# A change to a kernel

A Trainium2 kernel in Tile for eight cores. Each change is traced through the code before it is run; then its result is given, and at the end why.

## The inputs

From the reference program:

~~~python
kernel_name = 'mk_macaron_d1_jaxref_r4_ecf8da'
~~~

The reference program's inputs, by name, type and shape, before any split over the cores:

~~~text
L0_attn_x: bfloat16 [2, 1024, 512]
L0_attn_w_q: bfloat16 [512, 512]
L0_attn_w_k: bfloat16 [512, 512]
L0_attn_w_v: bfloat16 [512, 512]
L0_attn_w_o: bfloat16 [512, 512]
L0_ffn_weight: bfloat16 [512, 512]
L0_ffn_bias: bfloat16 [512]
L0_ffn_ln_gamma: bfloat16 [512]
L0_ffn_ln_beta: bfloat16 [512]
~~~

## The kernel

This version passes the check below. Parts that the changes do not touch are left out, as marked.

~~~python
import numpy as np
import ml_dtypes
import concourse.bass as bass
import concourse.tile as tile
from concourse import mybir
from concourse.libnrt import ArmIdentity
from concourse.kernels.custom_comms.operand import get_peer_info
BF = mybir.dt.bfloat16
F32 = mybir.dt.float32
I16 = mybir.dt.int16
I32 = mybir.dt.int32
AF = mybir.ActivationFunctionType
AL = mybir.AluOpType
AX = mybir.AxisListType
ET = mybir.EngineType
SHIFT = 35.0
L_LO = 1e-25
L_HI = 1e33
LN_EPS = 1e-5
EPS_LL = 1e-10 / (1.0 + 1e-5)
HALF_LL = 0.5 * (1.0 + 1e-5) ** -0.5
SLOT = (0, 2, 1, 3)
SCALE = float(1.0 / np.sqrt(32.0))
def input_shard_spec():
    heads = (("core_b", "hbm"), None)
    return {
        "L0_attn_x": ("core_a", None, None),
        "L0_attn_w_q": heads,
        "L0_attn_w_k": heads,
        "L0_attn_w_v": heads,
    }
def _constants():
    ident = np.eye(128, dtype=np.float32)
# ... lines 34 to 43 left out
    cos = np.tile(np.cos(emb).T, (4, 1))
    sin = np.tile(np.sin(emb).T, (4, 1))
# ... lines 46 to 50 left out
_BY = {}
# ... lines 52 to 54 left out
def _peer(arm, r):
    dst = _BY[arm.logical - arm.logical % 8 + r].pa
    return get_peer_info(arm.pa, dst)
def kernel(tc, ins, outs):
# ... lines 59 to 64 left out
    with (
        tc.sbuf_pool(name="cpool", bufs=1) as cp,
        tc.sbuf_pool(name="wpool", bufs=1) as wp,
        tc.sbuf_pool(name="stat", bufs=4) as sp,
        tc.sbuf_pool(name="work", bufs=3) as wk,
        tc.sbuf_pool(name="probs", bufs=4) as pb,
        tc.psum_pool(name="psum", bufs=2) as pp,
    ):
        gat = [cp.tile([128, 4, 4, 128], BF, name=f"gat{t}") for t in range(2)]
        PW = [128, 64, 64]
        crecv = [cp.tile([128, 4, PW[p]], BF, name=f"crecv{p}") for p in range(3)]
        yrecv = [cp.tile([PW[p], 8, 512], BF, name=f"yrecv{p}") for p in range(3)]
        frecv = cp.tile([1, 8, 16], F32, name="frecv")
        crecv_x = cp.tile([128, 4, 256], BF, name="crecv_x")
        yrecv_x = cp.tile([128, 8, 2, 512], BF, name="yrecv_x")
        pid = nc.sync.partition_id()
        with tc.collective(
            replica_groups=[list(range(8))],
            shared_outs=[b[:] for b in (*gat, *crecv, *yrecv, frecv, crecv_x, yrecv_x)],
            sems=16,
        ) as cc:
            g_sem, c_sem, y_sem = cc.sems[0:2], cc.sems[2:5], (cc.sems[5:7], cc.sems[7:9], cc.sems[9:11])
            f_sem, cx_sem, yx_sem, g2_sem = cc.sems[11], cc.sems[12], cc.sems[13:15], cc.sems[15]
            def group_send(jobs, with_flag=False):
                total, ftotal = {}, set()
                for arm in tc.SwitchCoreId([ET.Pool], n=128):
                    me = arm.logical % 8
                    g, j = me // 4 * 4, me % 4
                    order = (j ^ 2, j ^ 3, j ^ 1, j) if SLOT[j] < 2 else (j ^ 1, j, j ^ 2, j ^ 3)
                    for k, (dst_of, src_of, recvs) in enumerate(jobs):
                        for r in order:
                            info = _peer(arm, g + r)
                            sem = next(sem for sem, senders, _ in recvs if j in senders)
                            cc.remote_dma(
                                dst_of(j), src_of(r), remote_sem=sem,
                                pid=info.peer_pid, routing_id=info.peer_routing_id,
                                dma_engine_mask=info.peer_dma_mask,
                            )
                        for q, (_, senders, _) in enumerate(recvs):
                            inc = sum(
                                bin(_peer(_BY[arm.logical - me + g + x], me).peer_dma_mask).count("1") for x in senders
                            )
                            total.setdefault((k, q), set()).add(inc)
                    if with_flag:
                        finc = 0
                        for r in range(8):
                            info = _peer(arm, r)
                            cc.remote_dma(
                                frecv[:, me, :], flag[:], remote_sem=f_sem, pid=info.peer_pid,
                                routing_id=info.peer_routing_id, dma_engine_mask=info.peer_dma_mask,
                            )
                            finc += bin(_peer(_BY[arm.logical - me + r], me).peer_dma_mask).count("1")
                        ftotal.add(finc)
                for k, (_, _, recvs) in enumerate(jobs):
                    for q, (sem, _, bufs) in enumerate(recvs):
                        assert len(total[k, q]) == 1, total
                        cc.wait_inc(sem, total[k, q].pop(), acquire=bufs, expected_ns=2200)
                if with_flag:
                    assert len(ftotal) == 1, ftotal
                    cc.wait_inc(f_sem, ftotal.pop(), acquire=[frecv[:]], expected_ns=2200)
            region = tc.manual_schedule(engines={ET.PE, ET.Activation, ET.DVE})
            region.__enter__()
            wf = wp.tile([128, 4, 512], BF, name="wf")
            wv_ = ins["L0_ffn_weight"].rearrange("(o p) f -> p o f", p=128)
            cst = cp.tile([128, 256], BF, name="cst")
# ... lines 130 to 133 left out
            xs = cp.tile([128, 2, 512], BF, name="xs")
            j = pid % 4
            nc.sync.dma_start(out=xs[:, 0, :], in_=x_d[bass.ds((j % 2) * 256 + (j // 2) * 128, 128), :])
            nc.sync.dma_start(out=xs[0:64, 1, :], in_=x_d[bass.ds(j * 64 + 512, 64), :])
            nc.sync.dma_start(out=xs[64:128, 1, :], in_=x_d[bass.ds(j * 64 + 768, 64), :])
            gb = cp.tile([8, 128], BF, name="gb")
            nc.sync.dma_start(out=gb[0:4, :], in_=ins["L0_ffn_ln_gamma"].rearrange("(a p) -> a p", p=128))
            nc.sync.dma_start(out=gb[4:8, :], in_=ins["L0_ffn_ln_beta"].rearrange("(a p) -> a p", p=128))
            brow0 = cp.tile([1, 512], BF, name="brow0")
            nc.sync.dma_start(out=brow0[:], in_=ins["L0_ffn_bias"].rearrange("(a p) -> a p", a=1))
            wqkv = wp.tile([128, 3, 512], BF, name="wqkv")
            for i, n in enumerate(("L0_attn_w_k", "L0_attn_w_q", "L0_attn_w_v")):
                nc.sync.dma_start(out=wqkv[:, i, :], in_=ins[n][:, :])
            trig = cp.tile([128, 2, 1024], F32, name="trig")
            tv = trig_d[:, :].rearrange("p (a t) -> p a t", a=2)
            for c in range(2):
                nc.sync.dma_start(out=trig[:, :, 512 * c : 512 * c + 512], in_=tv[:, :, 512 * c : 512 * c + 512])
            wo = wp.tile([128, 4, 512], BF, name="wo")
            nc.sync.dma_start(out=wo[:], in_=ins["L0_attn_w_o"].rearrange("(o p) f -> p o f", p=128))
            ident = cst[:, 0:128]
            rot = cst[:, 128:256]
            ones_f = cp.tile([128, 128], F32, name="ones_f")
            nc.vector.memset(ones_f[:], 1.0)
            ones_b = cp.tile([128, 128], BF, name="ones_b")
            nc.vector.memset(ones_b[:], 1.0)
            warm = cp.tile([128, 512], BF, name="warm_rhs")
            nc.vector.memset(warm[:], 0.0)
            eps_ll = cp.tile([128, 1], F32, name="eps_ll")
            nc.vector.memset(eps_ll[:], EPS_LL)
            eps_ln = cp.tile([128, 1], F32, name="eps_ln")
            nc.vector.memset(eps_ln[:], LN_EPS)
            nshift = cp.tile([128, 1], F32, name="nshift")
            nc.vector.memset(nshift[:], -SHIFT)
            mrow = cp.tile([128, 2, 128], BF, name="mrow")
# ... lines 168 to 170 left out
            vaug = cp.tile([128, 8, 4, 33], BF, name="vaug")
            nc.gpsimd.memset(vaug[:, :, :, 32:33], 1.0)
            def moments(src):
                n = src.shape[0]
                st = sp.tile([n, 6], F32, name="st", tag=f"st{n}")
                mv = sp.tile([n, 2], F32, name="mv", tag=f"mv{n}")
                nc.vector.bn_stats(st[:], src)
                nc.vector.bn_aggr(mv[:], st[:])
                return mv
            def rstd(mv, eps):
                n = mv.shape[0]
                rs = sp.tile([n, 1], F32, name="rs", tag=f"rs{n}")
                lnv = sp.tile([n, 1], F32, name="lnv", tag=f"lnv{n}")
                nc.scalar.activation(lnv[:], mv[:, 1:2], AF.Ln, bias=eps[0:n])
                nc.scalar.activation(rs[:], lnv[:], AF.Exp, scale=-0.5)
                return rs
            def ln_stats(src, eps):
                mv = moments(src)
                return mv, rstd(mv, eps)
            def dummy(n, where=None):
                if where is None:
                    where = pp.tile([128, 512], F32, name="warm", tag="big")[:]
                for _ in range(n):
                    nc.tensor.matmul(where, ones_b[:], warm[:], start=True, stop=True)
            def normed(src, mv, rs, tag):
                n = src.shape[0]
                xn = wk.tile([n, 512], BF, name="xn", tag=f"{tag}{n}", bufs=2)
                nc.vector.tensor_scalar(
                    out=xn[:], in0=src, scalar1=mv[:, 0:1], scalar2=rs[:], op0=AL.subtract, op1=AL.mult
                )
                return xn
            def transposed(xn, tag="m"):
                n = xn.shape[0]
                ps = pp.tile([128, 4, n], BF, name="t_ps", tag=tag)
                for ft in range(4):
                    nc.tensor.transpose(ps[:, ft, :], xn[:, ft * 128 : ft * 128 + 128], ident[0:n, 0:n])
                return ps
            def parts(xn, split, tag="m"):
                n = xn.shape[0]
                out = []
                for a, b in ((0, split), (split, 4)):
                    ps = pp.tile([128, b - a, n], BF, name="t_ps", tag=tag)
                    for ft in range(a, b):
                        nc.tensor.transpose(ps[:, ft - a, :], xn[:, ft * 128 : ft * 128 + 128], ident[0:n, 0:n])
                    out.append(ps)
                return out
            def normed_parts(src, mv, rs, split, tag):
                n = src.shape[0]
                xn = wk.tile([n, 512], BF, name="xn", tag=f"{tag}{n}", bufs=2)
                for c in (slice(0, 128 * split), slice(128 * split, 512)):
                    nc.vector.tensor_scalar(
                        out=xn[:, c], in0=src[:, c], scalar1=mv[:, 0:1], scalar2=rs[:], op0=AL.subtract, op1=AL.mult
                    )
                return xn
            brow = cp.tile([1, 512], BF, name="brow")
            nc.gpsimd.tensor_scalar(out=brow[:], in0=brow0[:], scalar1=0.5, scalar2=None, op0=AL.mult)
            asum = cp.tile([128, 3], F32, name="asum")
            junk = [wk.tile([128, 1024], BF, name=f"junk{i}", tag=f"junk{i}", bufs=1) for i in range(2)]
            wt_ps = []
            def w_transposes(os_):
                for o in os_:
                    for ft in range(4):
                        nc.tensor.transpose(
                            wt_ps[ft // 2][:, ft % 2, o * 128 : o * 128 + 128],
                            wf[:, o, ft * 128 : ft * 128 + 128], ident,
                        )
            def xt_evac(xt_ps):
                xt = wk.tile([128, 4, 128], BF, name="xt", tag="xt", bufs=2)
                for ft in range(4):
                    nc.scalar.activation(
                        xt[:, ft, :], xt_ps[:, ft, :], AF.Identity, scale=gcol[:, ft : ft + 1],
                        bias=gcol[:, 4 + ft : 5 + ft],
                    )
                return xt
            def ffn1(t, xt):
                for ft in range(4):
                    nc.tensor.matmul(ys[t][:], xt[:, ft, :], wt[:, ft, :], start=False, stop=(ft == 3))
            wti = wp.tile([128, 4, 512], I16, name="wti")
            wt = wp.tile([128, 4, 512], BF, name="wt")
            wT = wp.tile([128, 3, 4, 128], BF, name="wT")
            wR = wp.tile([128, 2, 4, 128], BF, name="wR")
            x1 = cp.tile([128, 2, 512], BF, name="x1")
            xn2t = [cp.tile([128, 4, 128], BF, name=f"xn2t{t}") for t in range(2)]
            g_job = [
                (lambda s: gat[0][:, SLOT[s]], lambda r: xn2t[0][:],
                 [(g_sem[0], (0, 2), [gat[0][:, 0:2]]), (g2_sem, (1, 3), [gat[0][:, 2:4]])]),
                (lambda s: gat[1][:, s], lambda r: xn2t[1][:], [(g_sem[1], range(4), [gat[1][:]])]),
            ]
            def rotated(i):
                src = wT[:, i].rearrange("p f (h a k) -> p (f h) a k", a=2, k=16)
                dst = wR[:, i].rearrange("p f (h a k) -> p (f h) a k", a=2, k=16)
                nc.vector.tensor_scalar(
                    out=dst[:, :, 0, :], in0=src[:, :, 1, :], scalar1=-1.0, scalar2=None, op0=AL.mult
                )
                nc.vector.tensor_copy(dst[:, :, 1, :], src[:, :, 0, :])
            ys = [pp.tile([128, 512], F32, name="y", tag="o") for _ in range(2)]
            spare = ys[1][:]
            dummy(7, spare)
            wt_ps += [pp.tile([128, 2, 512], BF, name="wt_ps", tag="big") for _ in range(2)]
            nc.scalar.activation(
# ... lines 271 to 278 left out
            tot = pp.tile([128, 4], F32, name="tot", tag="m")
            nc.tensor.matmul(tot[:, 0:3], ones_f[:], asum[:], start=True, stop=True)
            w_transposes((2, 3))
            winv = cp.tile([128, 3], F32, name="winv")
# ... lines 283 to 288 left out
            gb_ps = pp.tile([128, 8], BF, name="gb_ps", tag="m")
            nc.tensor.transpose(gb_ps[:], gb[:], cst[0:8, 0:8])
            nc.tensor.matmul(ys[0][:], ident, xs[:, 0, :], start=True, stop=False)
            gcol = cp.tile([128, 8], F32, name="gcol")
# ... lines 293 to 305 left out
            def clip(ft):
                nc.vector.tensor_scalar(
                    out=wt[:, ft, :], in0=wti[:, ft, :], scalar1=-1.0, scalar2=1.0, op0=AL.max, op1=AL.min
                )
            xt = wk.tile([128, 4, 128], BF, name="xt", tag="xt", bufs=2)
# ... lines 311 to 317 left out
            for ft in range(2, 4):
                nc.vector.tensor_scalar(
                    out=xt[:, ft, :], in0=xt_ps[1][:, ft - 2, :], scalar1=gcol[:, ft : ft + 1],
                    scalar2=gcol[:, 4 + ft : 5 + ft], op0=AL.mult, op1=AL.add,
                )
            clip(2)
            clip(3)
            dummy(1, spare)
            for ft in range(4):
                nc.tensor.matmul(ys[0][:], xt[:, ft, :], wt[:, ft, :], start=False, stop=(ft == 3))
            w_ps = [transposed(wqkv[:, i, :], "big") for i in range(2)]
            mv1 = moments(xs[:, 1, :])
            rs1 = rstd(mv1, eps_ll)
            mv2 = moments(ys[0][:])
            xn = normed(xs[:, 1, :], mv1, rs1, "xn")
            nc.scalar.copy(wT[:, 0], w_ps[0][:])
            rs2 = rstd(mv2, eps_ln)
            xn2 = normed_parts(ys[0][:], mv2, rs2, 3, "xn2")
            xt_ps = transposed(xn, "big")
            xt = wk.tile([128, 4, 128], BF, name="xt", tag="xt", bufs=2)
            def xt_part(fts):
                for ft in fts:
                    nc.scalar.activation(
                        xt[:, ft, :], xt_ps[:, ft, :], AF.Identity, scale=gcol[:, ft : ft + 1],
                        bias=gcol[:, 4 + ft : 5 + ft],
                    )
            xt_part((0, 1))
            dummy(2, spare)
            xt2_ps = parts(xn2, 3)
            nc.scalar.copy(xn2t[0][:, 0:3, :], xt2_ps[0][:])
            xt_part((2, 3))
            nc.vector.tensor_copy(xn2t[0][:, 3:4, :], xt2_ps[1][:])
            group_send(g_job[0:1])
            nc.tensor.matmul(ys[1][:], ident, xs[:, 1, :], start=True, stop=False)
            nc.tensor.matmul(ys[1][:], ones_b[0:1, :], brow[:], start=False, stop=False)
            ffn1(1, xt)
            w_psv = transposed(wqkv[:, 2, :], "m")
            nc.vector.tensor_copy(wT[:, 1], w_ps[1][:])
            rotated(0)
            nc.scalar.copy(wT[:, 2], w_psv[:])
            nc.scalar.copy(x1[:, 0, :], ys[0][:])
            woT = wp.tile([128, 4, 512], BF, name="woT")
            woC = wp.tile([128, 4, 512], BF, name="woC")
            x1C = cp.tile([128, 512], BF, name="x1C")
            wtg = wp.tile([128, 4, 512], BF, name="wtg")
            bcol = cp.tile([128, 4, 64], BF, name="bcol")
            nc.gpsimd.tensor_copy(
                bcol[:], gcol[:, 4:8].rearrange("p (a b) -> p a b", b=1).to_broadcast([128, 4, 64])
            )
            zb = cp.tile([64, 512], F32, name="zb")
            def prep_wo(half):
                w_ps = pp.tile([128, 2, 512], BF, name="wo_ps", tag="m")
                for o in range(4):
                    for f in range(2):
                        ft = 2 * half + f
                        nc.tensor.transpose(
                            w_ps[:, f, o * 128 : o * 128 + 128], wo[:, o, ft * 128 : ft * 128 + 128], ident
                        )
                cm_ps = pp.tile([128, 2], F32, name="cm_ps", tag="m")
                for f in range(2):
                    ft = 2 * half + f
                    for o in range(4):
                        nc.tensor.matmul(
                            cm_ps[:, f : f + 1], wo[:, o, ft * 128 : ft * 128 + 128], ones_b[:, 0:1],
                            start=(o == 0), stop=(o == 3),
                        )
                nc.vector.tensor_copy(woT[:, 2 * half : 2 * half + 2, :], w_ps[:])
                cm = sp.tile([128, 2], F32, name="cm")
                nc.vector.tensor_scalar(out=cm[:], in0=cm_ps[:], scalar1=1.0 / 512, scalar2=None, op0=AL.mult)
                return half, cm
            def centre_wo(state):
                half, cm = state
                for f in range(2):
                    ft = 2 * half + f
                    nc.vector.tensor_scalar(
                        out=woC[:, ft, :], in0=woT[:, ft, :], scalar1=cm[:, f : f + 1], scalar2=None, op0=AL.subtract
                    )
            def centre_x1():
                mv = moments(x1[:, 1, :])
                nc.vector.tensor_scalar(
                    out=x1C[:], in0=x1[:, 1, :], scalar1=mv[:, 0:1], scalar2=None, op0=AL.subtract
                )
            def prep_weight():
                for ft in range(4):
                    nc.vector.tensor_scalar(
                        out=wtg[:, ft, :], in0=wt[:, ft, :], scalar1=gcol[:, ft : ft + 1], scalar2=None, op0=AL.mult
                    )
            def prep_bias(z_ps, fts):
                if z_ps is None:
                    z_ps = pp.tile([64, 512], F32, name="z_ps", tag="m")
                    nc.tensor.matmul(z_ps[:], ones_b[0:1, 0:64], brow[:], start=True, stop=False)
                for ft in fts:
                    nc.tensor.matmul(z_ps[:], bcol[:, ft, :], wt[:, ft, :], start=False, stop=(ft == 3))
                if 3 in fts:
                    nc.vector.tensor_copy(zb[:], z_ps[:])
                return z_ps
            rotated(1)
            mv3 = moments(ys[1][:])
            rs3 = rstd(mv3, eps_ln)
            nmr = sp.tile([128, 1], F32, name="nmr")
            nc.vector.tensor_scalar(
                out=nmr[:], in0=mv3[:, 0:1], scalar1=rs3[:], scalar2=-1.0, op0=AL.mult, op1=AL.mult
            )
            xn2b = wk.tile([128, 512], BF, name="xn", tag="xn2128", bufs=2)
            nc.scalar.activation(xn2b[:], ys[1][:], AF.Identity, scale=rs3[:], bias=nmr[:])
            def send_tile1():
                xt2_ps = transposed(xn2b, "o")
                nc.scalar.copy(xn2t[1][:], xt2_ps[:])
                nc.scalar.copy(x1[:, 1, :], ys[1][:])
                group_send(g_job[1:2])
            qk = [cp.tile([128, 1024], BF, name="kT"), cp.tile([128, 1024], BF, name="qT")]
            kT, qT = qk
            pend = {}
            def proj(which, g):
                ps = pp.tile([128, 2, 256], F32, name="pj", tag="m" if g else "big")
                for a, w in enumerate((wT,) if g else (wT, wR)):
                    for ft in range(4):
                        if g < 2:
                            tok = gat[0][:, 2 * g : 2 * g + 2, ft, :]
                        else:
                            tok = gat[1][:, :, ft, 64 * (g - 2) : 64 * (g - 2) + 64]
                        nc.tensor.matmul(ps[:, a, :], w[:, which, ft, :], tok, start=(ft == 0), stop=(ft == 3))
                if g:
                    sb = wk.tile([128, 256], BF, name="pj_sb", tag="pj_sb")
                    if g == 1:
                        nc.scalar.copy(sb[:], ps[:, 0, :])
                    else:
                        nc.vector.tensor_copy(sb[:], ps[:, 0, :])
                    pend[which, g] = (ps, sb)
                else:
                    pend[which, g] = (ps, None)
            def rope(which, g):
                ps, sb = pend.pop((which, g))
                cs = slice(256 * g, 256 * g + 256)
                if sb is not None:
                    nc.tensor.matmul(ps[:, 1, :], rot, sb[:], start=True, stop=True)
                tmp = wk.tile([128, 2, 256], F32, name="tmp", tag="tmp")
                nc.vector.tensor_tensor(out=tmp[:], in0=ps[:, 0:2, :], in1=trig[:, :, cs], op=AL.mult)
                eng = nc.gpsimd if which == 0 else nc.vector
                eng.tensor_tensor(out=qk[which][:, cs], in0=tmp[:, 0, :], in1=tmp[:, 1, :], op=AL.add)
            def vproj(g, n=2):
                ps = pp.tile([128, 4, 128], F32, name="vps", tag="o" if g < 2 else "m")
                for k in range(n):
                    for ft in range(4):
                        if g < 2:
                            nc.tensor.matmul(
                                ps[:, k, :], gat[0][:, 2 * g + k, ft, :], wT[:, 2, ft, :],
                                start=(ft == 0), stop=(ft == 3),
                            )
                            continue
                        for b in range(2):
                            nc.tensor.matmul(
                                ps[64 * b : 64 * b + 64, k, :],
                                gat[1][:, 2 * k + b, ft, 64 * (g - 2) : 64 * (g - 2) + 64],
                                wT[:, 2, ft, :], start=(ft == 0), stop=(ft == 3),
                            )
                eng = nc.scalar.copy if g < 2 else nc.vector.tensor_copy
                eng(vaug[:, 2 * g : 2 * g + n, :, 0:32], ps[:, 0:n, :].rearrange("p k (h d) -> p k h d", h=4))
            PIECES = [[(0, 1), (2, 3)], [(4, 5)], [(6, 7)]]
            ctxT = [cp.tile([128, 256 * len(g)], BF, name=f"ctxT{p}") for p, g in enumerate(PIECES)]
            CHUNKS = {
# ... lines 479 to 481 left out
            UNITS = [(grp, kts, pair) for grp in CHUNKS for kts in CHUNKS[grp] for pair in range(2)]
            o_tiles = {}
            probs = {}
            def scores(i):
                grp, kts, pair = UNITS[i]
                s_ps = pp.tile([128, 2, 512], F32, name="s_ps", tag="big")
# ... lines 488 to 513 left out
                pt = pb.tile([128, 2, 512], BF, name="pt", tag="pt")
                nc.scalar.activation(pt[:, :, 0:col], s_ps[:, :, 0:col], AF.Exp, bias=nshift[:], scale=SCALE)
                probs[i] = (pt, segs)
            def open_bank(grp):
                if grp not in o_tiles:
                    bank = pp.tile([128, 512], F32, name="o_ps", tag="o")
                    o_tiles[grp] = [bank[:, 0:264].rearrange("p (a h d) -> p a h d", a=2, h=4), 0, bank]
            def weigh(i):
# ... lines 522 to 526 left out
                for kt, q, c0 in segs:
                    for hh in range(2):
# ... lines 529 to 534 left out
                        o_tiles[grp][1] += 1
            def keep_warm(grp, n):
                open_bank(grp)
                for _ in range(n):
                    nc.tensor.matmul(
                        o_tiles[grp][2][:, 264:512], ones_b[:], warm[:, 0:248], start=o_tiles[grp][1] == 0,
                        stop=o_tiles[grp][1] == 0,
                    )
            def to_ctx(cq, dst, split=1):
                n = cq.shape[1]
                c_ps = pp.tile([128, n, 128], BF, name="c_ps", tag="m")
                for i in range(n):
                    nc.tensor.transpose(c_ps[:, i, :], cq[:, i, :], ident)
                if split == 2:
                    nc.vector.tensor_copy(dst, c_ps[:, 0, :].rearrange("p (a t) -> p a t", a=2))
                else:
                    nc.vector.tensor_copy(dst.rearrange("p (n t) -> p n t", n=n), c_ps[:])
            eq = cp.tile([128, 4, 8], BF, name="eq")
            flag = cp.tile([1, 16], F32, name="flag")
            def normalise(k):
                grp = (2 * k, 2 * k + 1)
                o_ps = o_tiles[grp][0]
                ls = o_ps[:, :, :, 32:33]
                lc = sp.tile([128, 2, 4, 1], F32, name="lc", tag="lc")
                nc.vector.tensor_scalar(out=lc[:], in0=ls, scalar1=L_HI, scalar2=L_LO, op0=AL.min, op1=AL.max)
                rl = sp.tile([128, 2, 4, 1], F32, name="rl", tag="rl")
                nc.vector.reciprocal(rl[:], lc[:])
                cq = wk.tile([128, 2, 4, 32], BF, name="cq", tag="cq")
                nc.vector.tensor_tensor(
                    out=cq[:], in0=o_ps[:, :, :, 0:32], in1=rl[:].to_broadcast([128, 2, 4, 32]), op=AL.mult
                )
                nc.vector.tensor_tensor(
                    out=eq[:, k].rearrange("p (a b c) -> p a b c", a=2, c=1), in0=lc[:], in1=ls, op=AL.is_equal
                )
                pend["n", k] = cq
            def context(k):
                cq = pend.pop(("n", k))
                p = max(k - 1, 0)
                to_ctx(
                    cq[:].rearrange("p a h d -> p a (h d)"),
                    ctxT[p][:, 256 * (k % 2) : 256 * (k % 2) + 256] if p == 0 else ctxT[p][:],
                )
            def exact():
                ctx_x = cp.tile([128, 4, 256], BF, name="ctx_x")
                for q in range(8):
                    cqs = wk.tile([128, 1, 128], BF, name="cqs", tag="cqs", bufs=2)
                    nk = 128 * (q + 1)
                    qc = slice(128 * q, 128 * q + 128)
                    for h in range(4):
                        hp = slice(32 * h, 32 * h + 32)
                        s2 = pp.tile([128, 1024], F32, name="s2", tag="big")
# ... lines 586 to 588 left out
                        mx = sp.tile([128, 3], F32, name="mx", tag="mx", bufs=2)
# ... lines 590 to 595 left out
                        dg = wk.tile([128, 128], BF, name="dg", tag="dg", bufs=2)
# ... lines 597 to 599 left out
                        st = pp.tile([128, 1024], F32, name="sT", tag="big")
# ... lines 601 to 606 left out
                        pt = pb.tile([128, 1024], BF, name="ptx", tag="pt")
                        nc.scalar.activation(pt[:, 0:nk], st[:, 0:nk], AF.Exp, scale=SCALE)
                        o2 = pp.tile([128, 33], F32, name="o2", tag="m")
# ... lines 610 to 614 left out
                        r2 = sp.tile([128, 1], F32, name="r2", tag="r2", bufs=2)
# ... lines 616 to 621 left out
                    else:
                        r, col = 2 * (q % 2), 128 + 64 * (q // 2 - 2)
                        to_ctx(cqs[:], ctx_x[:, r : r + 2, col : col + 64], split=2)
                return ctx_x
            def piece_job(p):
                w = PW[p]
                def mine(r):
                    r = r if p else SLOT[r]
                    return ctxT[p][:, r * w : r * w + w]
                return (lambda s: crecv[p][:, s, :], mine, [(c_sem[p], range(4), [crecv[p][:]])])
            def project(cr, sel, t, part, o=None):
                n = cr.shape[2]
                if part == 0:
                    o = pp.tile([n, 512], F32, name="op", tag="m")
                    nc.tensor.matmul(o[:], sel, x1[:, t, :], start=True, stop=False)
                for s in ((0,), (1, 2, 3))[part]:
                    nc.tensor.matmul(o[:], cr[:, s, :], woT[:, s, :], start=False, stop=(s == 3))
                return o
            def tail_norm(o):
                n = o.shape[0]
                x2 = wk.tile([n, 512], BF, name="x2", tag=f"x2{n}", bufs=2)
                mv, rs = ln_stats(o[:], eps_ll)
                nc.vector.tensor_copy(x2[:], o[:])
                return x2, normed(x2[:], mv, rs, "xn")
            def tail_in(state):
                x2, xn = state
                n = x2.shape[0]
                y = pp.tile([n, 512], F32, name="y2", tag="o")
                nc.tensor.matmul(y[:], ones_b[0:1, 0:n], brow[:], start=True, stop=False)
                xt_ps = transposed(xn)
                xt = wk.tile([128, 4, n], BF, name="xt", tag=f"xt{n}", bufs=2)
                for ft in range(4):
                    gained(nc.vector, xt, xt_ps, ft)
                return x2, y, xt
            def gained(eng, xt, xt_ps, ft, base=0):
                if eng is nc.scalar:
                    nc.scalar.activation(
                        xt[:, ft, :], xt_ps[:, ft - base, :], AF.Identity, scale=gcol[:, ft : ft + 1],
                        bias=gcol[:, 4 + ft : 5 + ft],
                    )
                else:
                    eng.tensor_scalar(
                        out=xt[:, ft, :], in0=xt_ps[:, ft - base, :], scalar1=gcol[:, ft : ft + 1],
                        scalar2=gcol[:, 4 + ft : 5 + ft], op0=AL.mult, op1=AL.add,
                    )
            def tail_mm(state, fts):
                x2, y, xt = state
                for ft in fts:
                    nc.tensor.matmul(y[:], xt[:, ft, :], wt[:, ft, :], start=False, stop=(ft == 3))
            def tail_out(state):
                x2, y, xt = state
                n = x2.shape[0]
                yo = wk.tile([n, 512], BF, name="yo", tag=f"yo{n}", bufs=2)
                nc.vector.tensor_tensor(out=yo[:], in0=y[:], in1=x2[:], op=AL.add)
                return yo
            def project_of(p, part, o=None):
                return project(crecv[p], ident if p == 0 else cst[:, 64 * (p - 1) : 64 * p], min(p, 1), part, o)
            def centred(p):
                xT = wk.tile([128, 4, 64], BF, name="xT", tag="xT", bufs=2)
                sq = wk.tile([128, 4, 64], BF, name="sq", tag="sq", bufs=2)
                sel = cst[:, 64 * (p - 1) : 64 * p]
                x_ps = []
                for hf in range(2):
                    ps = pp.tile([128, 2, 64], F32, name="x_ps", tag="big")
                    for f in range(2):
                        cs = slice(128 * (2 * hf + f), 128 * (2 * hf + f) + 128)
                        nc.tensor.matmul(ps[:, f, :], x1C[:, cs], sel, start=True, stop=False)
                        for r in range(4):
                            nc.tensor.matmul(ps[:, f, :], woC[:, r, cs], crecv[p][:, r, :], start=False, stop=(r == 3))
                    x_ps.append(ps)
                for k in range(2):
                    nc.scalar.activation(sq[:, 2 * k : 2 * k + 2, :], x_ps[k][:], AF.Square)
                    nc.vector.tensor_copy(xT[:, 2 - 2 * k : 4 - 2 * k, :], x_ps[1 - k][:])
                return xT, sq
            def row_scale(sq):
                v_ps = pp.tile([64, 1], F32, name="v_ps", tag="o")
                for ft in range(4):
                    nc.tensor.matmul(v_ps[:], sq[:, ft, :], ones_b[:, 0:1], start=(ft == 0), stop=(ft == 3))
                lnv = sp.tile([64, 1], F32, name="lnv", tag="lnv64")
                rs = sp.tile([64, 1], F32, name="rs", tag="rs64")
                nc.scalar.activation(lnv[:], v_ps[:], AF.Ln, scale=1.0 / 512, bias=eps_ll[0:64])
                nc.scalar.activation(rs[:], lnv[:], AF.Exp, scale=-0.5)
                return rs
            def ffn2(xT, rs, o):
                z = wk.tile([64, 512], F32, name="z", tag="z", bufs=2)
                nc.vector.tensor_tensor(out=z[:], in0=o[:], in1=zb[:], op=AL.add)
                yo = wk.tile([64, 512], BF, name="yo", tag="yo64", bufs=2)
                y = [pp.tile([64, 256], F32, name="y2", tag="o") for _ in range(2)]
# ... lines 710 to 716 left out
                return yo
            def send_out(p, yo):
                for arm in tc.SwitchCoreId([ET.Pool, ET.SP], n=128):
                    me = arm.logical % 8
                    info = _peer(arm, 0)
                    slot = me if p else me // 4 * 4 + SLOT[me % 4]
                    if me:
                        cc.remote_dma(
                            yrecv[p][:, slot, :], yo[:], remote_sem=y_sem[p][me // 4], pid=info.peer_pid,
                            routing_id=info.peer_routing_id, dma_engine_mask=info.peer_dma_mask,
                        )
                    else:
                        t0 = (0, 512, 768)[p]
                        nc.sync.dma_start(out=out_d[0, t0 : t0 + PW[p], :], in_=yo[:])
            def store_out(p, batches=(0, 1)):
                w = PW[p]
                t0 = (0, 512, 768)[p]
                for arm in tc.SwitchCoreId([ET.Pool, ET.SP], n=128):
                    if arm.logical % 8:
                        continue
                    for b in batches:
                        lo = 1 - b
                        inc = sum(
                            bin(_peer(_BY[arm.logical + 4 * b + r], 0).peer_dma_mask).count("1")
                            for r in range(lo, 4)
                        )
                        got = yrecv[p][:, 4 * b + lo : 4 * b + 4, :]
                        cc.wait_inc(y_sem[p][b], inc, acquire=[got])
                        nc.sync.dma_start(
                            out=out_d[b, t0 + lo * w : t0 + 4 * w, :].rearrange("(j p) f -> p j f", p=w), in_=got
                        )
            H = {}
            fill = {
                0: lambda: H.update(w0=prep_wo(0)),
                1: lambda: (proj(0, 2), proj(1, 2)),
                2: lambda: (normalise(0), rope(0, 2), rope(1, 2)),
                3: lambda: (vproj(2), centre_wo(H["w0"])),
                4: lambda: (context(0), proj(0, 3)),
                5: lambda: (proj(1, 3), normalise(1)),
                6: lambda: (rope(0, 3), rope(1, 3)),
                7: lambda: (context(1), group_send([piece_job(0)])),
                8: lambda: vproj(3),
                9: lambda: (H.update(w1=prep_wo(1)), centre_wo(H["w1"])),
                10: lambda: H.update(a=project_of(0, 0)),
                11: lambda: (project_of(0, 1, H["a"]), normalise(2), H.update(a=tail_norm(H["a"]))),
                12: lambda: (context(2), group_send([piece_job(1)])),
                13: lambda: H.update(a=tail_in(H["a"])),
                14: lambda: (tail_mm(H["a"], (0, 1)), centre_x1()),
                15: lambda: (tail_mm(H["a"], (2, 3)), send_out(0, tail_out(H["a"])), store_out(0, (0,))),
                16: lambda: (keep_warm((6, 7), 2), prep_weight()),
                17: lambda: keep_warm((6, 7), 2),
                18: lambda: keep_warm((6, 7), 1),
            }
            proj(0, 0)
            proj(1, 0)
            rope(0, 0)
            rope(1, 0)
            proj(0, 1)
            proj(1, 1)
            send_tile1()
            scores(0)
# ... lines 778 to 793 left out
            cnt = pp.tile([1, 32], F32, name="cnt", tag="o")
            nc.tensor.matmul(cnt[:], ones_b[:, 0:1], eq[:].rearrange("p a b -> p (a b)"), start=True, stop=True)
            bad = sp.tile([1, 1], F32, name="bad")
# ... lines 797 to 806 left out
            anybad = sp.tile([1, 1], F32, name="anybad")
# ... lines 808 to 810 left out
            flag_i = sp.tile([1, 1], I32, name="flag_i")
            nc.vector.tensor_copy(flag_i[:], anybad[:])
            oC = project_of(2, 0)
            project_of(2, 1, oC)
            rsC = row_scale(sqC)
            send_out(2, ffn2(xC, rsC, oC))
            store_out(2)
            v = nc.values_load(flag_i[:])
            with tc.If(v > 0):
                ctx_x = exact()
                group_send([(lambda s: crecv_x[:, s, :], lambda r: ctx_x[:, r, :], [(cx_sem, range(4), [crecv_x[:]])])])
                y_x = cp.tile([128, 2, 512], BF, name="y_x")
                for t in range(2):
                    cr = crecv_x[:, :, 128 * t : 128 * t + 128]
                    o = project(cr, ident, t, 0)
                    project(cr, ident, t, 1, o)
                    st = tail_in(tail_norm(o))
                    tail_mm(st, range(4))
                    yt = tail_out(st)
                    nc.vector.tensor_copy(y_x[:, t, :], yt[:])
                for arm in tc.SwitchCoreId([ET.Pool, ET.SP], n=128):
                    me = arm.logical % 8
                    info = _peer(arm, 0)
                    cc.remote_dma(
                        yrecv_x[:, me], y_x[:], remote_sem=yx_sem[me // 4], pid=info.peer_pid,
                        routing_id=info.peer_routing_id, dma_engine_mask=info.peer_dma_mask,
                    )
                    if me == 0:
                        for b in range(2):
# ... lines 840 to 843 left out
                            got = yrecv_x[:, 4 * b : 4 * b + 4]
                            cc.wait_inc(yx_sem[b], inc, acquire=[got])
                            for r in range(4):
                                t0 = 128 * SLOT[r]
# ... lines 848 to 855 left out
~~~

## The check

Each version is built for the chip and then run in the instruction-level simulator with its race detector on. The run must end, and the outputs must be finite and agree with the reference within bounds. A version can fail by a data race, a semaphore race, a deadlock, NaN or inf, wrong values, a read of memory that it has not written, or a refusal by the build. The simulator fills memory that was never written with NaN and refuses most reads of bytes that still belong to an earlier tile. Tile gives a tile its slot at its first write; tiles of one tag take their slots in the order in which the code first writes them, while other ready work may be reordered; a deadlock over slots is found when the kernel is built.

## Change 1, to the kernel above

~~~diff
--- before.py
+++ after.py
@@ -70,7 +70,7 @@
         tc.sbuf_pool(name="probs", bufs=4) as pb,
         tc.psum_pool(name="psum", bufs=2) as pp,
     ):
-        gat = [cp.tile([128, 4, 4, 128], BF, name=f"gat{t}") for t in range(2)]
+        gat = [cp.tile([128, 4, 4, 128], BF, name="gat0"), cp.tile([128, 2, 4, 4, 64], BF, name="gat1")]
         PW = [128, 64, 64]
         crecv = [cp.tile([128, 4, PW[p]], BF, name=f"crecv{p}") for p in range(3)]
         yrecv = [cp.tile([PW[p], 8, 512], BF, name=f"yrecv{p}") for p in range(3)]
@@ -81,10 +81,10 @@
         with tc.collective(
             replica_groups=[list(range(8))],
             shared_outs=[b[:] for b in (*gat, *crecv, *yrecv, frecv, crecv_x, yrecv_x)],
-            sems=16,
+            sems=17,
         ) as cc:
             g_sem, c_sem, y_sem = cc.sems[0:2], cc.sems[2:5], (cc.sems[5:7], cc.sems[7:9], cc.sems[9:11])
-            f_sem, cx_sem, yx_sem, g2_sem = cc.sems[11], cc.sems[12], cc.sems[13:15], cc.sems[15]
+            f_sem, cx_sem, yx_sem, g2_sem, g3_sem = cc.sems[11], cc.sems[12], cc.sems[13:15], cc.sems[15], cc.sems[16]
             def group_send(jobs, with_flag=False):
                 total, ftotal = {}, set()
                 for arm in tc.SwitchCoreId([ET.Pool], n=128):
@@ -146,10 +146,10 @@
                 nc.sync.dma_start(out=wqkv[:, i, :], in_=ins[n][:, :])
             trig = cp.tile([128, 2, 1024], F32, name="trig")
             tv = trig_d[:, :].rearrange("p (a t) -> p a t", a=2)
-            for c in range(2):
-                nc.sync.dma_start(out=trig[:, :, 512 * c : 512 * c + 512], in_=tv[:, :, 512 * c : 512 * c + 512])
             wo = wp.tile([128, 4, 512], BF, name="wo")
+            nc.sync.dma_start(out=trig[:, :, 0:512], in_=tv[:, :, 0:512])
             nc.sync.dma_start(out=wo[:], in_=ins["L0_attn_w_o"].rearrange("(o p) f -> p o f", p=128))
+            nc.sync.dma_start(out=trig[:, :, 512:1024], in_=tv[:, :, 512:1024])
             ident = cst[:, 0:128]
             rot = cst[:, 128:256]
             ones_f = cp.tile([128, 128], F32, name="ones_f")
@@ -250,11 +250,12 @@
             wT = wp.tile([128, 3, 4, 128], BF, name="wT")
             wR = wp.tile([128, 2, 4, 128], BF, name="wR")
             x1 = cp.tile([128, 2, 512], BF, name="x1")
-            xn2t = [cp.tile([128, 4, 128], BF, name=f"xn2t{t}") for t in range(2)]
+            xn2t = [cp.tile([128, 4, 128], BF, name="xn2t0"), cp.tile([128, 2, 4, 64], BF, name="xn2t1")]
             g_job = [
                 (lambda s: gat[0][:, SLOT[s]], lambda r: xn2t[0][:],
                  [(g_sem[0], (0, 2), [gat[0][:, 0:2]]), (g2_sem, (1, 3), [gat[0][:, 2:4]])]),
-                (lambda s: gat[1][:, s], lambda r: xn2t[1][:], [(g_sem[1], range(4), [gat[1][:]])]),
+                (lambda s: gat[1][:, 0, s], lambda r: xn2t[1][:, 0], [(g_sem[1], range(4), [gat[1][:, 0]])]),
+                (lambda s: gat[1][:, 1, s], lambda r: xn2t[1][:, 1], [(g3_sem, range(4), [gat[1][:, 1]])]),
             ]
             def rotated(i):
                 src = wT[:, i].rearrange("p f (h a k) -> p (f h) a k", a=2, k=16)
@@ -326,36 +327,6 @@
             for ft in range(4):
                 nc.tensor.matmul(ys[0][:], xt[:, ft, :], wt[:, ft, :], start=False, stop=(ft == 3))
             w_ps = [transposed(wqkv[:, i, :], "big") for i in range(2)]
-            mv1 = moments(xs[:, 1, :])
-            rs1 = rstd(mv1, eps_ll)
-            mv2 = moments(ys[0][:])
-            xn = normed(xs[:, 1, :], mv1, rs1, "xn")
-            nc.scalar.copy(wT[:, 0], w_ps[0][:])
-            rs2 = rstd(mv2, eps_ln)
-            xn2 = normed_parts(ys[0][:], mv2, rs2, 3, "xn2")
-            xt_ps = transposed(xn, "big")
-            xt = wk.tile([128, 4, 128], BF, name="xt", tag="xt", bufs=2)
-            def xt_part(fts):
-                for ft in fts:
-                    nc.scalar.activation(
-                        xt[:, ft, :], xt_ps[:, ft, :], AF.Identity, scale=gcol[:, ft : ft + 1],
-                        bias=gcol[:, 4 + ft : 5 + ft],
-                    )
-            xt_part((0, 1))
-            dummy(2, spare)
-            xt2_ps = parts(xn2, 3)
-            nc.scalar.copy(xn2t[0][:, 0:3, :], xt2_ps[0][:])
-            xt_part((2, 3))
-            nc.vector.tensor_copy(xn2t[0][:, 3:4, :], xt2_ps[1][:])
-            group_send(g_job[0:1])
-            nc.tensor.matmul(ys[1][:], ident, xs[:, 1, :], start=True, stop=False)
-            nc.tensor.matmul(ys[1][:], ones_b[0:1, :], brow[:], start=False, stop=False)
-            ffn1(1, xt)
-            w_psv = transposed(wqkv[:, 2, :], "m")
-            nc.vector.tensor_copy(wT[:, 1], w_ps[1][:])
-            rotated(0)
-            nc.scalar.copy(wT[:, 2], w_psv[:])
-            nc.scalar.copy(x1[:, 0, :], ys[0][:])
             woT = wp.tile([128, 4, 512], BF, name="woT")
             woC = wp.tile([128, 4, 512], BF, name="woC")
             x1C = cp.tile([128, 512], BF, name="x1C")
@@ -381,10 +352,44 @@
                             cm_ps[:, f : f + 1], wo[:, o, ft * 128 : ft * 128 + 128], ones_b[:, 0:1],
                             start=(o == 0), stop=(o == 3),
                         )
+                return half, w_ps, cm_ps
+            def evac_wo(state):
+                half, w_ps, cm_ps = state
                 nc.vector.tensor_copy(woT[:, 2 * half : 2 * half + 2, :], w_ps[:])
                 cm = sp.tile([128, 2], F32, name="cm")
                 nc.vector.tensor_scalar(out=cm[:], in0=cm_ps[:], scalar1=1.0 / 512, scalar2=None, op0=AL.mult)
                 return half, cm
+            mv1 = moments(xs[:, 1, :])
+            rs1 = rstd(mv1, eps_ll)
+            mv2 = moments(ys[0][:])
+            xn = normed(xs[:, 1, :], mv1, rs1, "xn")
+            nc.scalar.copy(wT[:, 0], w_ps[0][:])
+            rs2 = rstd(mv2, eps_ln)
+            xn2 = normed_parts(ys[0][:], mv2, rs2, 3, "xn2")
+            xt_ps = transposed(xn, "big")
+            xt = wk.tile([128, 4, 128], BF, name="xt", tag="xt", bufs=2)
+            def xt_part(fts):
+                for ft in fts:
+                    nc.scalar.activation(
+                        xt[:, ft, :], xt_ps[:, ft, :], AF.Identity, scale=gcol[:, ft : ft + 1],
+                        bias=gcol[:, 4 + ft : 5 + ft],
+                    )
+            xt_part((0, 1))
+            dummy(2, spare)
+            xt2_ps = parts(xn2, 3)
+            nc.scalar.copy(xn2t[0][:, 0:3, :], xt2_ps[0][:])
+            xt_part((2, 3))
+            nc.vector.tensor_copy(xn2t[0][:, 3:4, :], xt2_ps[1][:])
+            group_send(g_job[0:1])
+            nc.tensor.matmul(ys[1][:], ident, xs[:, 1, :], start=True, stop=False)
+            nc.tensor.matmul(ys[1][:], ones_b[0:1, :], brow[:], start=False, stop=False)
+            w0 = prep_wo(0)
+            ffn1(1, xt)
+            w_psv = transposed(wqkv[:, 2, :], "m")
+            nc.vector.tensor_copy(wT[:, 1], w_ps[1][:])
+            rotated(0)
+            nc.scalar.copy(wT[:, 2], w_psv[:])
+            nc.scalar.copy(x1[:, 0, :], ys[0][:])
             def centre_wo(state):
                 half, cm = state
                 for f in range(2):
@@ -412,6 +417,7 @@
                     nc.vector.tensor_copy(zb[:], z_ps[:])
                 return z_ps
             rotated(1)
+            w0 = evac_wo(w0)
             mv3 = moments(ys[1][:])
             rs3 = rstd(mv3, eps_ln)
             nmr = sp.tile([128, 1], F32, name="nmr")
@@ -422,9 +428,10 @@
             nc.scalar.activation(xn2b[:], ys[1][:], AF.Identity, scale=rs3[:], bias=nmr[:])
             def send_tile1():
                 xt2_ps = transposed(xn2b, "o")
-                nc.scalar.copy(xn2t[1][:], xt2_ps[:])
+                for k in range(2):
+                    nc.scalar.copy(xn2t[1][:, k], xt2_ps[:, :, 64 * k : 64 * k + 64])
                 nc.scalar.copy(x1[:, 1, :], ys[1][:])
-                group_send(g_job[1:2])
+                group_send(g_job[1:3])
             qk = [cp.tile([128, 1024], BF, name="kT"), cp.tile([128, 1024], BF, name="qT")]
             kT, qT = qk
             pend = {}
@@ -435,7 +442,7 @@
                         if g < 2:
                             tok = gat[0][:, 2 * g : 2 * g + 2, ft, :]
                         else:
-                            tok = gat[1][:, :, ft, 64 * (g - 2) : 64 * (g - 2) + 64]
+                            tok = gat[1][:, g - 2, :, ft, :]
                         nc.tensor.matmul(ps[:, a, :], w[:, which, ft, :], tok, start=(ft == 0), stop=(ft == 3))
                 if g:
                     sb = wk.tile([128, 256], BF, name="pj_sb", tag="pj_sb")
@@ -468,7 +475,7 @@
                         for b in range(2):
                             nc.tensor.matmul(
                                 ps[64 * b : 64 * b + 64, k, :],
-                                gat[1][:, 2 * k + b, ft, 64 * (g - 2) : 64 * (g - 2) + 64],
+                                gat[1][:, g - 2, 2 * k + b, ft, :],
                                 wT[:, 2, ft, :], start=(ft == 0), stop=(ft == 3),
                             )
                 eng = nc.scalar.copy if g < 2 else nc.vector.tensor_copy
@@ -633,15 +640,15 @@
                 n = cr.shape[2]
                 if part == 0:
                     o = pp.tile([n, 512], F32, name="op", tag="m")
-                    nc.tensor.matmul(o[:], sel, x1[:, t, :], start=True, stop=False)
-                for s in ((0,), (1, 2, 3))[part]:
-                    nc.tensor.matmul(o[:], cr[:, s, :], woT[:, s, :], start=False, stop=(s == 3))
+                    if sel is not None:
+                        nc.tensor.matmul(o[:], sel, x1[:, t, :], start=True, stop=False)
+                for s in ((0, 1), (2, 3))[part] if sel is None else ((0,), (1, 2, 3))[part]:
+                    nc.tensor.matmul(o[:], cr[:, s, :], woT[:, s, :], start=sel is None and s == 0, stop=(s == 3))
                 return o
-            def tail_norm(o):
-                n = o.shape[0]
-                x2 = wk.tile([n, 512], BF, name="x2", tag=f"x2{n}", bufs=2)
-                mv, rs = ln_stats(o[:], eps_ll)
-                nc.vector.tensor_copy(x2[:], o[:])
+            def tail_norm(o, t):
+                x2 = wk.tile([128, 512], BF, name="x2", tag="x2", bufs=2)
+                nc.vector.tensor_tensor(out=x2[:], in0=o[:], in1=x1[:, t, :], op=AL.add)
+                mv, rs = ln_stats(x2[:], eps_ll)
                 return x2, normed(x2[:], mv, rs, "xn")
             def tail_in(state):
                 x2, xn = state
@@ -675,7 +682,7 @@
                 nc.vector.tensor_tensor(out=yo[:], in0=y[:], in1=x2[:], op=AL.add)
                 return yo
             def project_of(p, part, o=None):
-                return project(crecv[p], ident if p == 0 else cst[:, 64 * (p - 1) : 64 * p], min(p, 1), part, o)
+                return project(crecv[p], None if p == 0 else cst[:, 64 * (p - 1) : 64 * p], min(p, 1), part, o)
             def centred(p):
                 xT = wk.tile([128, 4, 64], BF, name="xT", tag="xT", bufs=2)
                 sq = wk.tile([128, 4, 64], BF, name="sq", tag="sq", bufs=2)
@@ -747,22 +754,24 @@
                         )
             H = {}
             fill = {
-                0: lambda: H.update(w0=prep_wo(0)),
-                1: lambda: (proj(0, 2), proj(1, 2)),
-                2: lambda: (normalise(0), rope(0, 2), rope(1, 2)),
-                3: lambda: (vproj(2), centre_wo(H["w0"])),
-                4: lambda: (context(0), proj(0, 3)),
-                5: lambda: (proj(1, 3), normalise(1)),
-                6: lambda: (rope(0, 3), rope(1, 3)),
+                0: lambda: (proj(0, 2), proj(1, 2), centre_wo(w0)),
+                1: lambda: (rope(0, 2), rope(1, 2)),
+                2: lambda: (normalise(0), proj(0, 3)),
+                3: lambda: (context(0), proj(1, 3)),
+                4: lambda: (rope(0, 3), rope(1, 3)),
+                5: lambda: (vproj(2), normalise(1)),
+                6: lambda: H.update(w1=evac_wo(prep_wo(1))),
                 7: lambda: (context(1), group_send([piece_job(0)])),
-                8: lambda: vproj(3),
-                9: lambda: (H.update(w1=prep_wo(1)), centre_wo(H["w1"])),
+                8: lambda: (vproj(3), centre_wo(H["w1"])),
+                9: lambda: keep_warm((4, 5), 2),
                 10: lambda: H.update(a=project_of(0, 0)),
-                11: lambda: (project_of(0, 1, H["a"]), normalise(2), H.update(a=tail_norm(H["a"]))),
-                12: lambda: (context(2), group_send([piece_job(1)])),
-                13: lambda: H.update(a=tail_in(H["a"])),
-                14: lambda: (tail_mm(H["a"], (0, 1)), centre_x1()),
-                15: lambda: (tail_mm(H["a"], (2, 3)), send_out(0, tail_out(H["a"])), store_out(0, (0,))),
+                11: lambda: (project_of(0, 1, H["a"]), H.update(a=tail_norm(H["a"], 0)), normalise(2)),
+                12: lambda: keep_warm((6, 7), 2),
+                13: lambda: (H.update(a=tail_in(H["a"])), context(2), group_send([piece_job(1)])),
+                14: lambda: tail_mm(H["a"], (0, 1)),
+                15: lambda: (
+                    tail_mm(H["a"], (2, 3)), send_out(0, tail_out(H["a"])), store_out(0, (0,)), centre_x1(),
+                ),
                 16: lambda: (keep_warm((6, 7), 2), prep_weight()),
                 17: lambda: keep_warm((6, 7), 2),
                 18: lambda: keep_warm((6, 7), 1),
@@ -822,9 +831,9 @@
                 y_x = cp.tile([128, 2, 512], BF, name="y_x")
                 for t in range(2):
                     cr = crecv_x[:, :, 128 * t : 128 * t + 128]
-                    o = project(cr, ident, t, 0)
-                    project(cr, ident, t, 1, o)
-                    st = tail_in(tail_norm(o))
+                    o = project(cr, None, t, 0)
+                    project(cr, None, t, 1, o)
+                    st = tail_in(tail_norm(o, t))
                     tail_mm(st, range(4))
                     yt = tail_out(st)
                     nc.vector.tensor_copy(y_x[:, t, :], yt[:])
~~~

### Trace

1. Hunks in order.
 - `gat1` becomes [128,2,4,4,64].
 - `sems` 16 to 17, adding `g3_sem`.
 - `trig` halves load around `wo`.
 - `xn2t1` becomes [128,2,4,64]; the tile-1 job splits in two.
 - `prep_wo` splits into PE work and `evac_wo`. The stretch from `mv1` to the `x1` copy moves below it, with `w0 = prep_wo(0)` before `ffn1` and `evac_wo(w0)` after `rotated(1)` (tag "m").
 - `send_tile1`, `proj` and `vproj` get new indices.
 - `project` with `sel=None` drops the identity matmul; `tail_norm` adds `x1`, with tag "x2".
 - `fill` is reordered; the fallback calls follow suit.

2. `gat1` layout. A partition holds 2·4·4·64 = 2048 bf16, as 4·4·128 did; `xn2t1` stays at 512 elements. The send `gat[1][:, 0, s]` is [128,4,64], and so is `xn2t[1][:, 0]`. The writer `nc.scalar.copy(xn2t[1][:, k], xt2_ps[:, :, 64 * k : 64 * k + 64])` matches for k=0 and 1, so both halves are written before the send. Reader `gat[1][:, g - 2, :, ft, :]` is [128,4,64] = 256 columns for `ps[:, a, :]`. For g=2 that is the old columns 0..63, for g=3 columns 64..127. `vproj` takes [128,64] for 64 output partitions. The token order is preserved.

3. Could the two semaphores be met by one another's increments? Job 0 names only `g_sem[1]`, job 1 only `g3_sem`. `total` is keyed (k,q) = (0,0) and (1,0), each the sum over four senders' masks, and each receiver gets four sends per job. `cc.sems[16]` is the 17th entry, used nowhere else in print. All sends come before either wait. The acquires `gat[1][:, 0]` and `gat[1][:, 1]` are disjoint and together cover the tile; `proj(…,2)` depends on the first and `proj(…,3)` on the second.

4. DMA order. `wo` and both `trig` halves are still fully written, each byte once, by loads that precede `prep_wo` and `rope` in the code. Tile orders the readers by data.

5. The gravest suspicion: tag "m" has two slots. The parts of `xt2_ps` take both and are read by `nc.scalar.copy(xn2t[0][:, 0:3, :], ...)` and the DVE copy. Then `prep_wo(0)` takes both (`w_ps`, `cm_ps`) without evacuating, and `w_psv = transposed(wqkv[:, 2, :], "m")` needs a third. Its slot is freed only by `evac_wo`, which stands later in the code. Does this close a cycle?
 - PE order: `prep_wo` transposes, `cm` matmuls, `ffn1`, `w_psv` transposes.
 - DVE order: `xn2t[0]` copy, `wT[:, 1]` copy, `rotated(0)`, `rotated(1)`, `evac_wo`, `moments(ys[1])`.
 - ACT order: `xt_part((2, 3))`, `wT[:, 2]` copy, `x1[:, 0]` copy, then the Ln of `rs3`.

6. Each DVE entry up to `evac_wo` needs: `xt2_ps[1]` of "m" and `w_ps[1]` of "big" (earlier PE transposes); `wT[:, 0]`, copied by ACT before `xt_part`; `wT[:, 1]`, DVE's own; and the outputs of `prep_wo`, which precede the blocked transposes on PE. None needs `w_psv`. DVE therefore reaches `nc.vector.tensor_copy(woT[...], w_ps[:])`, frees the bank, PE proceeds and ACT copies `wT[:, 2]`. `moments(ys[1])` waits for `ffn1`, ahead of `w_psv` on PE. `nmr` waits for ACT's Ln, which waits for `w_psv`, whose release is already behind on DVE. No cycle, provided that the manual region fixes order per engine, as its `engines=` set suggests. The next "m" tiles, `proj(0, 1)` and `proj(1, 1)`, need `cm_ps` and `w_psv` released; both have their readers ahead.

7. Is the open `ys[1]` group hurt by `prep_wo`'s `start=True`? The Trainium skill's PSUM page limits that clear to the 2 KiB bank of the output. `cm_ps` and `w_ps` are "m" tiles and `ys[1]` is "o", so the banks differ. Inside `cm_ps` column 0's group ends before column 1's start, and only bits are cleared, not data.

8. The moved block's names: `bcol`, `gcol`, `wo`, `ones_b` and `woT` exist before use. `prep_wo` has its own local `w_ps`; the outer list, read by `w_ps[1][:]`, is intact. The Pool copy into `bcol` now precedes the first send in the code; it reads only `gcol`, written above.

9. `project` with `None`: part 0 runs s=0 with start=True, then s=1; part 1 runs s=2 and s=3, stop at 3. With `sel` given, s=0 keeps start=False after the identity matmul. `tail_norm` adds PSUM `o` [128,512] and SBUF bf16 `x1[:, t, :]`: one PSUM input, so the operand is legal on VectorE. `ident` used to add the same rows, so the sum agrees; statistics now come from bf16 `x2`, a small rounding change. `x1[:, 0]` is written by the ACT copy, `x1[:, 1]` in `send_tile1`. The printed callers pass `t`; lines 778 to 793 are out of view.

10. `fill`, "m" slots. Trip 0: `proj(0,2)` and `proj(1,2)` take both; the old trip 0 also took two, so the slots are free there. Trip 1's ropes free them. Trip 2 `proj(0,3)` holds one; trip 3 `context(0)` uses the other and frees it, then `proj(1,3)` takes it; trip 4 frees both. Trip 5 `vproj(2)`, trip 6 `prep_wo(1)` with both, evacuated at once. Trips 7 and 8 take one each. Trips 10 and 11 hold one for `o`, freed by `tail_norm`. Trip 13: `xt_ps`, then `c_ps`. The last trips, 16 to 18, take none. There is never a third tile whose release lies behind it.

11. Producers before readers. With causal 256-column groups the unit counts come to 2, 4, 6, 8, which suits `normalise` at 2, 5 and 11, though `CHUNKS` is not shown. Group (4,5) would start at unit 6: its `rope(…,2)` is now at 1 and `vproj(2)` at 5. `rope(…,3)` is at 4 and `vproj(3)` stays at 8, ahead of unit 12. `woT` half 1 is written at 6, read at 8 by `centre_wo` and at 11. `woC` is complete at 8, `x1C` at 15; `centred` is called in lines not shown, and nothing in print calls it before the fills end.

12. `keep_warm` and tag "o". At 9, group (4,5) is open or is opened harmlessly. At 12, (6,7) takes the slot whose tile (2,3) was last read by `normalise(1)` at 5; `y2` at 13 takes the slot freed by `normalise(2)` at 11. If the count is 0, start=True precedes all of the bank's sums; otherwise start=False leaves columns 0..263 alone.

13. Weighing: no race, bad shape or unwritten read follows from a printed line. The riskiest access is `w_psv`'s first write into a bank whose release is written later; the DVE order `rotated(1)`, then `w0 = evac_wo(w0)`, with no need of `w_psv`, closes it. The residue is the builder's treatment of that late release and the unseen loop lines. The forecast is a pass.

Verdict before the run: it passes the check (chance of passing: 80 in 100).

### Result

The version passed the check.

## Why change 1 passed

A near version deadlocked:

~~~text
concourse.bass_interp.DeadlockException: Deadlock detected!
Tile c_ps_2250 (needed by I-2251, InstMatmult from kernel.py::554) is waiting for a slot of tag 'm' of pool 'psum' (bufs=2); all of that tag's slots are held by cm_ps_2226, wo_ps_2217.
If the tiles on a line above must be live at the same time, raise bufs= for their tag or give some of them another tag.
Core 0, ins I-2252, InstMatmult from kernel.py::554 deadlocked waiting for instruction I-2251, InstMatmult from kernel.py::554 to start in instruction I-2252
Core 0, ins I-2253, InstTensorCopy from kernel.py::558 deadlocked waiting for instruction I-2252, InstMatmult from kernel.py::554 to complete in instruction I-2253
[cut]
~~~

From that version to this one:

~~~diff
--- before.py
+++ after.py
@@ -761,6 +761,6 @@
                 4: lambda: (rope(0, 3), rope(1, 3)),
                 5: lambda: (vproj(2), normalise(1)),
-                6: lambda: H.update(w1=prep_wo(1)),
-                7: lambda: (context(1), group_send([piece_job(0)]), H.update(w1=evac_wo(H["w1"]))),
+                6: lambda: H.update(w1=evac_wo(prep_wo(1))),
+                7: lambda: (context(1), group_send([piece_job(0)])),
                 8: lambda: (vproj(3), centre_wo(H["w1"])),
                 9: lambda: keep_warm((4, 5), 2),
~~~

The tag "m" has two slots, and the split of `prep_wo` lets both of its tiles, `wo_ps` and `cm_ps`, outlive the call. The fragile place is trip 7, where `to_ctx` takes an "m" tile for `c_ps`. The line that keeps it right is `6: lambda: H.update(w1=evac_wo(prep_wo(1)))`: both readers, the copy into `woT` and the scaling of `cm_ps`, are written before `context(1)` asks for a slot.

The near version left `prep_wo(1)` unevacuated at trip 6 and wrote `evac_wo` at the end of trip 7, after `context(1)` and its send. Its message says that `c_ps_2250` waits for a slot of tag 'm' held by `cm_ps_2226` and `wo_ps_2217`. The blocked copy, I-2253, is the DVE `tensor_copy` of `to_ctx`; the DVE copy that would free a slot is written behind it, so on a fixed DVE order the cycle closes.

The first use, `w0`, also delays `evac_wo` past a third "m" tile, `w_psv`. There the copy that reads `w_psv` is on ScalarE, and the VectorE work before `evac_wo` needs nothing from `w_psv`, so the release is reached. That the manual region fixes each engine's order is inferred from its `engines=` set and fits both runs.

On a chip. No chip run of this version is shown, and a pass in the simulator leaves that open.

The trace in hindsight. The forecast was right. Steps 5 and 6 decided the early `w_psv` case by following the VectorE order; step 10 closed the trip that broke in the near version with "trip 6 `prep_wo(1)` with both, evacuated at once", though step 13 ranked `w_psv` as the riskier place. The recount of step 10 holds: two slots at trip 6, one at 7, one at 8, and `o` alone over 10 and 11. The pass settles the doubt about the late release that `w_psv` waits for and the unseen loop in lines 778 to 793. Step 11 rested on `CHUNKS`, left out, and step 6 on a guess about the region's fixed order. The trace named no second fault.

To carry over. When a helper that fills PSUM tiles is split from the evacuation that frees them, count the slots of that tag at each later allocation, and check whether the releasing instruction stands behind, on its own engine, an instruction that needs the blocked tile.
